# Moving the router's transposes, logits and ranks to PSUM bank F0, and moving the zero-tile DMA to the GpSimd queue

A Trainium2 kernel in raw Bass, reviewed for correctness before it was run.

## The reference

~~~python
import numpy as np
import jax
import jax.numpy as jnp
def _softmax(x, axis=-1):
    return jax.nn.softmax(x, axis=axis)
def _gelu(x):
    return jax.nn.gelu(x, approximate=True)
def _silu(x):
    return jax.nn.silu(x)
def _sigmoid(x):
    return jax.nn.sigmoid(x)
def _layernorm(x, axis=-1, eps=1e-05):
    m = jnp.mean(x, axis=axis, keepdims=True)
    v = jnp.var(x, axis=axis, keepdims=True)
    return (x - m) / jnp.sqrt(v + eps)
def _scatter_add(tgt, idx, src, axis=0):
    return tgt.at[idx].add(src)
def _segment_sum(src, seg, n):
    return jax.ops.segment_sum(src, seg, n)
kernel_name = 'mk_adaln_d1_jaxref_r8_3658cc'
def setup_inputs(seed: int=0):
    np.random.seed(seed)
    _w = jnp.asarray
    def _L0_attn_setup():
        import jax, jax.numpy as jnp
        import numpy as np
        N_HEAD = 16
        EPS = 1e-06
        def _linear_attention(q, k, v):
            B, H, D = (q.shape[1], q.shape[2], q.shape[3])
            def step(carry, qkv_t):
                S, z = carry
                qt, kt, vt = qkv_t
                S = S + kt[..., :, None] * vt[..., None, :]
                z = z + kt
                num = jnp.einsum('bhi,bhij->bhj', qt, S)
                den = jnp.sum(qt * z, axis=-1, keepdims=True)
                return ((S, z), num / (den + EPS))
            S0 = jnp.zeros((B, H, D, D), q.dtype)
            z0 = jnp.zeros((B, H, D), q.dtype)
            _, y = jax.lax.scan(step, (S0, z0), (q, k, v))
            return y
        key = jax.random.key(seed)
        k1, k2, k3 = jax.random.split(key, 3)
        B, T, C = (2, 256, 128)
        x = jax.random.normal(k1, (B, T, C), dtype=jnp.float32)
        w_attn = jax.random.normal(k2, (C, 3 * C), dtype=jnp.float32) * 0.02
        w_proj = jax.random.normal(k3, (C, C), dtype=jnp.float32) * 0.02
        return {'x': x, 'w_attn': w_attn, 'w_proj': w_proj}
    _L0_attn_in = _L0_attn_setup()
    def _L0_ffn_setup():
        import jax, jax.numpy as jnp
        import numpy as np
        D = 128
        H = 512
        E = 8
        B, N = (2, 256)
        key = jax.random.key(seed)
        ks = jax.random.split(key, 5)
        x = jax.random.normal(ks[0], (B, N, D), dtype=jnp.float32)
        W1 = jax.random.normal(ks[1], (E, D, H), dtype=jnp.float32) / np.sqrt(D)
        W2 = jax.random.normal(ks[2], (E, H, D), dtype=jnp.float32) / np.sqrt(H)
        Wg = jax.random.normal(ks[3], (D, E), dtype=jnp.float32) / np.sqrt(D)
        bg = jax.random.normal(ks[4], (E,), dtype=jnp.float32) * 0.01
        return {'x': x, 'W1': W1, 'W2': W2, 'Wg': Wg, 'bg': bg}
    _L0_ffn_in = _L0_ffn_setup()
    _L0_c = _w((lambda *s: np.random.randn(*s).astype(np.float32) * 0.05)(2, 128))
    _L0_wmod = _w((lambda *s: np.random.randn(*s).astype(np.float32) * 0.05)(128, 6 * 128) * 128 ** (-0.5))
    _d = {'L0_attn_x': _L0_attn_in['x'], 'L0_attn_w_attn': _L0_attn_in['w_attn'], 'L0_attn_w_proj': _L0_attn_in['w_proj'], 'L0_ffn_W1': _L0_ffn_in['W1'], 'L0_ffn_W2': _L0_ffn_in['W2'], 'L0_ffn_Wg': _L0_ffn_in['Wg'], 'L0_ffn_bg': _L0_ffn_in['bg'], 'L0_c': _L0_c, 'L0_wmod': _L0_wmod}
    _x0 = _d['L0_attn_x']
    _d['L0_attn_x'] = jax.random.normal(jax.random.fold_in(jax.random.key(seed), 1), (2, 2048, 128), dtype=_x0.dtype)
    del _x0
    return _d
def reference(L0_attn_x, L0_attn_w_attn, L0_attn_w_proj, L0_ffn_W1, L0_ffn_W2, L0_ffn_Wg, L0_ffn_bg, L0_c, L0_wmod):
    def _L0_attn_ref(x, w_attn, w_proj):
        import jax, jax.numpy as jnp
        import numpy as np
        N_HEAD = 16
        EPS = 1e-06
        def _linear_attention(q, k, v):
            B, H, D = (q.shape[1], q.shape[2], q.shape[3])
            def step(carry, qkv_t):
                S, z = carry
                qt, kt, vt = qkv_t
                S = S + kt[..., :, None] * vt[..., None, :]
                z = z + kt
                num = jnp.einsum('bhi,bhij->bhj', qt, S)
                den = jnp.sum(qt * z, axis=-1, keepdims=True)
                return ((S, z), num / (den + EPS))
            S0 = jnp.zeros((B, H, D, D), q.dtype)
            z0 = jnp.zeros((B, H, D), q.dtype)
            _, y = jax.lax.scan(step, (S0, z0), (q, k, v))
            return y
        B, T, C = x.shape
        H = N_HEAD
        D = C // H
        qkv = x @ w_attn
        q, k, v = jnp.split(qkv, 3, axis=-1)
        def to_tbhd(a):
            return a.reshape(B, T, H, D).transpose(1, 0, 2, 3)
        q = jax.nn.elu(to_tbhd(q)) + 1.0
        k = jax.nn.elu(to_tbhd(k)) + 1.0
        v = to_tbhd(v)
        y = _linear_attention(q, k, v)
        y = y.transpose(1, 0, 2, 3).reshape(B, T, C)
        return y @ w_proj
    def _L0_ffn_ref(x, W1, W2, Wg, bg):
        import jax, jax.numpy as jnp
        import numpy as np
        D = 128
        H = 512
        E = 8
        B, N = (2, 256)
        b, n, d = x.shape
        e = Wg.shape[1]
        xf = x.reshape(b * n, d)
        logits = xf @ Wg + bg
        one_hot = jax.nn.one_hot(jnp.argmax(logits, axis=-1), e, dtype=x.dtype)
        h = jax.nn.gelu(jnp.einsum('td,edh->eth', xf, W1), approximate=True)
        y = jnp.einsum('eth,ehd->etd', h, W2)
        out = jnp.einsum('etd,te->td', y, one_hot)
        return out.reshape(b, n, d)
    x = L0_attn_x
    mod = (_silu(L0_c) @ L0_wmod).reshape(L0_c.shape[0], 6, 1, -1)
    sa, ca, ga, sb, cb, gb = (mod[:, 0], mod[:, 1], mod[:, 2], mod[:, 3], mod[:, 4], mod[:, 5])
    ga = (2 * (ga >= 0) - 1) * jnp.maximum(jnp.abs(ga), 0.25)
    gb = (2 * (gb >= 0) - 1) * jnp.maximum(jnp.abs(gb), 0.25)
    h = _layernorm(x, axis=-1) * (1 + ca) + sa
    x = x + ga * _L0_attn_ref(h, L0_attn_w_attn, L0_attn_w_proj)
    h = _layernorm(x, axis=-1) * (1 + cb) + sb
    x = x + gb * _L0_ffn_ref(h, L0_ffn_W1, L0_ffn_W2, L0_ffn_Wg, L0_ffn_bg)
    return x
_drawn_inputs = setup_inputs
def setup_inputs(seed=0):
    import zlib
    import numpy as np
    out = dict(_drawn_inputs(seed))
    spreads = {}
    factors = {'L0_attn_w_attn': 8.0, 'L0_attn_w_proj': 8.0, 'L0_ffn_bg': 3.051}
    for name, (base, spread) in spreads.items():
        noise = np.random.default_rng([zlib.crc32(name.encode()), seed]).standard_normal(out[name].shape)
        drawn = base * np.exp(spread * noise) if base else spread * noise
        out[name] = jnp.asarray(drawn.astype(out[name].dtype))
    for name, factor in factors.items():
        out[name] = (out[name] * factor).astype(out[name].dtype)
    return out
~~~

## The kernel before

This version failed with a data race:

~~~text
PsumBankConflict: PSUM bank conflict (core 0): DVE READ(bank3) and the earlier PE WRITE(bank3) both use PSUM bank 3, partitions 0-31, and nothing orders them: the earlier instruction is PE instruction #340 and engine DVE is only synchronized with PE instructions through #336. Two engines may not access one 2048-byte PSUM bank within the same 32-partition quadrant at the same time, reads included and whether or not their bytes overlap (here partitions 0-127 on PE and 0-127 on DVE): the bank is one single-ported RAM per partition and the hardware does not arbitrate. On trn2 the NEFF runs to completion and NRT reports TRAINIUM_NC_ERROR_TYPE_PSUM_COLLISION (NRT_EXEC_COMPLETED_WITH_ERR, code 1004), a colliding read can return corrupted data and a colliding Activation or DVE write is mostly dropped; measured for every pairing of a PE write, an Activation read or write and a DVE read or write in one block, clean across quadrants and across banks. Order the two with a semaphore wait, or put them on different banks. (neuron-cc's scheduler fences such pairs, in a pass concourse does not run; Tile serializes the accesses to each PSUM bank.)
Prior Instruction I-2762 :  PE Matmult out=[dt.float32@bank3_set+384:[[512, 128], [1, 128]]] in=[dt.float32@ident_set:[[128, 128], [1, 128]], dt.float32@row_buf0_set+264:[[1056, 128], [1, 128]]] start_tensor_calc=True stop_tensor_calc=True is_transpose=True tile_size=(128, 128) tile_position=(0, 0) 
[cut]
~~~

Parts that the change does not touch are left out, as marked.

~~~python
from contextlib import ExitStack
import concourse.bass as bass
from concourse import mybir
F32 = mybir.dt.float32
I32 = mybir.dt.int32
ALU = mybir.AluOpType
ACT = mybir.ActivationFunctionType
AX = mybir.AxisListType
B, T, C = 2, 2048, 128
HEADS, HD = 16, 8
E, HID = 8, 512
P = 128
NT = B * T // P
GT = 4
G = NT // GT
L = 64
HC = HID // P
SLOT_TILES = NT + E - 1
EXPERT_TILES = NT + 1
REGION = EXPERT_TILES * P
QUADS = 4
ROW = 2 * C + 8
NO_TOKEN = 8192
RING = 4
ROUNDS = -(-SLOT_TILES // RING)
EPS = 1e-5
DEN_EPS = 1e-6
MOD_MIN = 0.25
# ... lines 29 to 38 left out
def build(nc, x, w_attn, w_proj, w1, w2, wg, bg, c, wmod, out):
    sorted_rows = nc.dram_tensor("sorted_rows", ((E * EXPERT_TILES + 1) * P, ROW), F32, kind="Internal").ap()
    with ExitStack() as ctx:
        def sb(name, shape, dt=F32):
            return ctx.enter_context(nc.sbuf_tensor(name, shape, dt))
        def sem(name):
            return ctx.enter_context(nc.semaphore(name))
# ... lines 46 to 99 left out
        qz = sb("qz", [P, GT * P])
        den = sb("den", [P, GT * HEADS])
        den_inv = sb("den_inv", [P, GT * HEADS])
        rden = [sb(f"rden{n}", [P, GT * P]) for n in range(2)]
        probs = sb("probs", [P, B, QUADS, QUADS * L])
        state = sb("state", [P, 2, B, C])
        y_n = sb("y_n", [P, 2, B, P])
        h2_t = sb("h2_t", [P, GT * P])
        logit = sb("logit", [P, GT, E])
        best = sb("best", [P, GT])
# ... lines 110 to 118 left out
        cnt = sb("cnt", [1, E])
        r_cmp = sb("r_cmp", [1, E, NT])
        tiles_e = sb("tiles_e", [1, E])
        tiles_cum = sb("tiles_cum", [1, E])
# ... lines 123 to 127 left out
        t_row_i = sb("t_row_i", [1, ROUNDS * RING], I32)
        t_code = sb("t_code", [1, ROUNDS], I32)
        slot_row = [v_m[0][:, n, 0:ROW] for n in range(RING)]
        gelu = [v_m[1][:, n, 0:HID].rearrange("p (k c) -> p k c", k=HC) for n in range(2)]
        flat_q = [q_m[n][:].rearrange("p n a t -> p (n a t)") for n in range(2)]
        y_row = [flat_q[0][:, n * C:(n + 1) * C] for n in range(RING)]
        gb_sel, y_gated, h_col = ([flat_q[1][:, (2 * i + n) * P:(2 * i + n + 1) * P] for n in range(2)]
                                  for i in range(3))
        w1_cur = [k_q[0][:, n, :] for n in range(2)]
        w2_cur = [k_q[1][:, n, :].rearrange("p (k c) -> p k c", k=HC) for n in range(2)]
        slot_token = [sb(f"slot_token{n}", [P, 1], I32) for n in range(RING)]
        gb_diff = sb("gb_diff", [P, C])
        bank = [ctx.enter_context(nc.psum_tensor(f"bank{n}", [P, 512], F32)) for n in range(8)]
        F0, F1, F2, S0, S1, ST, Y0, Y1 = bank
        score_bank, y_bank = [S0, S1], [Y0, Y1]
        LOGIT, RANK, TOTAL = (S0[:, 2 * P + i * GT * E:2 * P + (i + 1) * GT * E] for i in range(3))
        x_in = [sem(f"x_in{g}") for g in range(G)]
        c_in, wmod_in, wqkv_in, wproj_in, wgate_in, w1_in, w2_in = (
            sem(n) for n in ("c_in", "wmod_in", "wqkv_in", "wproj_in", "wgate_in", "w1_in", "w2_in"))
        consts, masks = sem("consts"), sem("masks")
        c_exp_done, c_ready, mod_mm, mod_ready = (sem(n) for n in ("c_exp_done", "c_ready", "mod_mm", "mod_ready"))
        var_ready, root_ready, norm_ready = sem("var_ready"), sem("root_ready"), sem("norm_ready")
        dve_chain, act_chain, pool_chain = sem("dve_chain"), sem("act_chain"), sem("pool_chain")
        xhat_ready, xt_mm, ht_ready = sem("xhat_ready"), sem("xt_mm"), sem("ht_ready")
        q_mm, k_mm, v_mm, kt_mm, den_mm = (sem(n) for n in ("q_mm", "k_mm", "v_mm", "kt_mm", "den_mm"))
        eq_ready, ek_ready, q_ready, k_ready, qm_ready = (
            sem(n) for n in ("eq_ready", "ek_ready", "q_ready", "k_ready", "qm_ready"))
        v_ready, kn_ready, kq_ready, qz_ready, inv_ready, inv_mm, rden_ready = (
            sem(n) for n in ("v_ready", "kn_ready", "kq_ready", "qz_ready", "inv_ready", "inv_mm", "rden_ready"))
        score_mm, probs_ready = sem("score_mm"), sem("probs_ready")
        kv_mm, state_ready, y_mm, y_ready = (sem(n) for n in ("kv_mm", "state_ready", "y_mm", "y_ready"))
        proj_mm, x1_ready = sem("proj_mm"), sem("x1_ready")
        var2_ready, guess2_ready, norm2_ready, plain_ready = (
            sem(n) for n in ("var2_ready", "guess2_ready", "norm2_ready", "plain_ready"))
        h2_ready, h2t_mm, h2t_ready, logit_mm, onehot_ready, rank_mm, slots_ready = (
            sem(n) for n in ("h2_ready", "h2t_mm", "h2t_ready", "logit_mm", "onehot_ready", "rank_mm",
                             "slots_ready"))
        scattered = [sem(f"scattered{n}") for n in range(2)]
        tails_ready, table_ready, closed = sem("tails_ready"), sem("table_ready"), sem("closed")
        row_in = [sem(f"row_in{n}") for n in range(RING)]
        row_mm, col_ready, w1c_ready, w2c_ready, up_mm, gelu_ready, down_mm, gated_ready, yrow_ready = (
# ... lines 169 to 171 left out
        def close_runs(eng, queue_experts):
            eng.wait_ge(tails_ready, 1)
            for e in queue_experts:
                row = eng.value_load(tail_i[0:1, e:e + 1], min_val=e * REGION, max_val=e * REGION + NT * P)
                eng.dma_start(sorted_rows[bass.ds(row, P)], zeros[:]).then_inc(closed, 16)
        x_v = x.rearrange("b (g s p) c -> b g p s c", s=2, p=P)
        out_rows = out.rearrange("b t c -> (b t) c")
        sorted_v = sorted_rows.rearrange("(n p) c -> n p c", p=P)
        blk = ctx.enter_context(nc.Block())
        @blk.sync
        def _(sp):
            with nc.allow_non_contiguous_dma(reason="256 values of c, by column"):
                sp.dma_start(c_col[:], c.rearrange("b c -> c b")).then_inc(c_in, 16)
            sp.dma_start(wmod_sb[:], wmod).then_inc(wmod_in, 16)
            for g in range(G):
                for b in range(B):
                    sp.dma_start(x_all[:, GT * g + 2 * b:GT * g + 2 * b + 2, :], x_v[b, g]).then_inc(x_in[g], 16)
            sp.dma_start(w1_all[:], w1.rearrange("e d h -> d e h")).then_inc(w1_in, 16)
            sp.dma_start(w2_all[:], w2.rearrange("e (k p) d -> p e k d", p=P)).then_inc(w2_in, 16)
            sp.wait_ge(pool_chain, 1)
            sp.dma_start(sorted_v[E * EXPERT_TILES], zeros[:]).then_inc(closed, 16)
            close_runs(sp, range(0, E, 2))
            sp.wait_ge(table_ready, 1)
            sp.wait_ge(closed, 16 * (E + 1))
            for n in range(2):
                sp.wait_ge(scattered[n], 16 * NT // 2 + n)
            def load(n, ring):
                tile = sp.value_load(t_row_i[0:1, n:n + 1] if isinstance(n, int) else t_row_i[0:1, bass.ds(n, 1)],
                                     min_val=0, max_val=E * EXPERT_TILES)
                wait_ge(sp, yrow_ready, n - RING + 1)
                sp.dma_start(slot_row[ring], sorted_v[bass.ds(tile, 1)].rearrange("o p c -> p (o c)")
                             ).then_inc(row_in[ring], 16)
            for ring in range(RING):
                load(ring, ring)
            with sp.Fori(1, ROUNDS - 1) as k:
                for ring in range(RING):
                    load(RING * k + ring, ring)
            for n in range(RING * (ROUNDS - 1), SLOT_TILES):
                load(n, n % RING)
            for ring in range(RING):
                sp.wait_ge(row_out[ring], 16 * len(range(ring, SLOT_TILES, RING)))
        @blk.gpsimd
        def _(pool):
            chain = Count(pool, pool_chain)
            chain.link(nc.gpsimd.memset(zeros[:], 0.0))
            chain.link(nc.gpsimd.memset(ident[:], 0.0))
            nc.gpsimd.affine_select(out=ident[:], in_=ident[:], compare_op=ALU.not_equal, fill=1.0, base=0,
                                    pattern=[[-1, P]], channel_multiplier=1).then_inc(consts, 1)
            chain.link(nc.gpsimd.memset(ones[:], 1.0))
            nc.gpsimd.affine_select(out=upper[:], in_=ones[:], compare_op=ALU.is_gt, fill=0.0, base=0,
                                    pattern=[[1, P]], channel_multiplier=-1).then_inc(consts, 1)
            bl = block[:].rearrange("p (h j) -> p h j", j=HD)
            chain.link(nc.gpsimd.affine_select(out=bl, in_=ones[:].rearrange("p (h j) -> p h j", j=HD),
                                               compare_op=ALU.is_ge, fill=0.0, base=0,
                                               pattern=[[-HD, HEADS], [0, HD]], channel_multiplier=1))
            nc.gpsimd.affine_select(out=bl, in_=bl, compare_op=ALU.is_ge, fill=0.0, base=HD - 1,
                                    pattern=[[HD, HEADS], [0, HD]], channel_multiplier=-1).then_inc(masks, 1)
            chain.link(nc.gpsimd.memset(causal[:], 1.0))
            for half in range(2):
                rows = slice(L * half, L * half + L)
                nc.gpsimd.affine_select(out=causal[rows], in_=causal[rows], compare_op=ALU.is_ge, fill=0.0, base=0,
                                        pattern=[[0, QUADS], [1, L]], channel_multiplier=-1).then_inc(masks, 1)
                pool.wait_ge(masks, 2 + half)
            for n in range(2):
                nc.gpsimd.memset(v_m[n][:], 0.0).then_inc(masks, 1)
            for n in range(2):
                nc.gpsimd.memset(k_q[n][:], 0.0).then_inc(masks, 1)
            for n in range(2):
                chain.link(nc.gpsimd.memset(row_buf[n][:, :, 2 * C:ROW], 0.0))
                meta = row_buf[n][:].rearrange("p (b s) r -> p b s r", b=B)
                chain.link(nc.gpsimd.iota(meta[:, :, :, 2 * C], pattern=[[T, B], [P, 2]],
                                          base=-NO_TOKEN - n * 2 * P, channel_multiplier=1,
                                          allow_small_or_imprecise_dtypes=True))
                chain.link(nc.gpsimd.iota(meta[:, :, :, 2 * C + 1], pattern=[[1, B], [0, 2]], base=0,
                                          channel_multiplier=0, allow_small_or_imprecise_dtypes=True))
            nc.gpsimd.iota(iota_tok[:], pattern=[[0, E], [P, NT]], base=0, channel_multiplier=0,
                           allow_small_or_imprecise_dtypes=True).then_inc(masks, 1)
            nc.gpsimd.iota(iota_tile[:], pattern=[[1, ROUNDS * RING], [0, E]], base=0, channel_multiplier=0,
# ... lines 250 to 259 left out
            def masked_q(f, par):
                there = f + 1 if isinstance(f, int) else pool.to_reg(f + 1)
                pool.wait_ge(mod_ready, 1)
                pool.wait_ge(q_ready, there)
                for a in range(QUADS):
                    last = nc.gpsimd.tensor_scalar(q_m[par][:, :, a, :], q_t[par][:].rearrange("p (n t) -> p n t", t=L),
                                                   quad_head[:, a:a + 1], None, ALU.mult)
                last.then_inc(qm_ready, 1)
            def route_root(r):
                pool.wait_ge(var2_ready, r + 1)
                nc.gpsimd.tensor_tensor(guess2[:], var2[:], minus_half[:], ALU.pow).then_inc(guess2_ready, 1)
            def route_scatter(r, par):
                there = r + 1 if isinstance(r, int) else pool.to_reg(r + 1)
                pool.wait_ge(masks, 10)
                pool.wait_ge(slots_ready, there)
                for t in range(GT):
                    pool.indirect_dma_start(sorted_rows,
                                            bass.IndirectOffsetOnAxis(ap=slot_i[par][:, t:t + 1], axis=0),
                                            row_buf[par][:, t, :], None).then_inc(scattered[par], 16)
            def step(g, par, front=True, route=True):
                if route:
                    route_root(g - 1)
# ... lines 282 to 293 left out
            def rows_out(n, ring):
                ready = n + 1 if isinstance(n, int) else pool.to_reg(n + 1)
                pool.wait_ge(scattered[0], 16 * NT // 2)
                pool.wait_ge(yrow_ready, ready)
                pool.indirect_dma_start(out_rows, bass.IndirectOffsetOnAxis(ap=slot_token[ring][:], axis=0),
                                        y_row[ring], None, bounds_check=B * T - 1, oob_is_err=False
# ... lines 300 to 306 left out
        def _(act):
# ... lines 308 to 327 left out
            def front_ht(f):
                act.wait_ge(xt_mm, f + 1)
                for b in range(B):
                    cols = slice(2 * P * b, 2 * P * b + 2 * P)
                    last = nc.scalar.activation(h_t[:, cols], F0[:, cols], ACT.Identity, bias=sa_col[:, b:b + 1],
                                                scale=ca1_col[:, b:b + 1])
                last.then_inc(ht_ready, 1)
# ... lines 335 to 343 left out
            def front_v(f, par):
                act.wait_ge(v_mm, f + 1)
                nc.scalar.activation(v_n[par][:], F0[:], ACT.Copy)
                for t in range(GT):
                    diag = v_m[par][:, t].rearrange("p (a w) -> p a w", w=P + HD)[:, :, 0:P].rearrange(
                        "p a (q r) -> p a q r", q=QUADS)[:, :, :, 0:HD]
                    last = nc.scalar.activation(diag, F0[:, t * P:(t + 1) * P].rearrange(
                        "p (q a j) -> p a q j", q=QUADS, a=QUADS), ACT.Copy)
                last.then_inc(v_ready, 1)
                act.wait_ge(k_ready, f + 1)
                for q in range(QUADS):
                    rows = slice(32 * q, 32 * q + 32)
                    last = nc.scalar.activation(k_q[par][rows, q, :], k_t[par][rows, :], ACT.Copy)
                last.then_inc(kq_ready, 1)
            def front_kn(f, par):
                act.wait_ge(kt_mm, f + 1)
                nc.scalar.activation(k_n[par][:], F1[:], ACT.Copy).then_inc(kn_ready, 1)
            def front_rden(f, par):
                act.wait_ge(inv_mm, f + 1)
                nc.scalar.activation(rden[par][:], F2[:], ACT.Copy).then_inc(rden_ready, 1)
            def route_norm(r, par):
                act.wait_ge(norm2_ready, r + 1)
                for t in range(GT):
                    last = nc.scalar.activation(row_buf[par][:, t, 0:C], row_buf[par][:, t, C:2 * C],
                                                ACT.Identity, bias=shift2[:, t:t + 1], scale=rstd2[:, t:t + 1])
                last.then_inc(plain_ready, 1)
            def route_turned(r):
                act.wait_ge(h2t_mm, r + 1)
                for half in range(2):
                    last = nc.scalar.activation(h2_t[:, 2 * P * half:2 * P * half + 2 * P],
                                                score_bank[half][:, 2 * P:4 * P], ACT.Copy)
                last.then_inc(h2t_ready, 1)
            def step(g, par, chain, front=True, norm=True, route=True):
                f, fpar = g + 1, 1 - par
                if front:
                    front_ht(f)
                    front_exp(f, chain)
                    front_v(f, fpar)
                if norm:
                    front_norm(f + 1)
                if route:
                    route_norm(g - 1, 1 - par)
                    route_turned(g - 1)
                if front:
                    front_kn(f, fpar)
                    front_rden(f, fpar)
            front_norm(0)
# ... lines 391 to 395 left out
            front_rden(0, 0)
            step(0, 0, chain, route=False)
            before = chain.n
            with act.Fori(0, G // 2 - 2) as k:
# ... lines 400 to 402 left out
            step(G - 3, 1, chain)
            step(G - 2, 0, chain, norm=False)
            step(G - 1, 1, None, front=False, norm=False)
            route_norm(G - 1, 1)
            route_turned(G - 1)
            close_runs(act, range(1, E, 2))
            def column(n, par):
                wait_ge(act, up_mm, n - 1)
                act.wait_ge(row_mm, n + 1)
                nc.scalar.activation(h_col[par], [F0, F1][par][:, 0:P], ACT.Copy).then_inc(col_ready, 1)
            def hidden(n, par):
                wait_ge(act, down_mm, n - 1)
                act.wait_ge(up_mm, n + 1)
                nc.scalar.activation(gelu[par], [S0, S1][par][:].rearrange("p (k c) -> p k c", k=HC), ACT.Gelu_apprx_tanh).then_inc(gelu_ready, 1)
            def experts(k, edge):
                for j in range(RING):
# ... lines 419 to 430 left out
        def _(dve):
            V = nc.vector
# ... lines 433 to 459 left out
            for b in range(B):
                last = V.tensor_copy(mod_bc[:, b].rearrange("p k c -> p (k c)"), [S0, S1][b][:])
                last.then_inc(probs_ready, 1)
            dve.wait_ge(probs_ready, 2)
# ... lines 464 to 473 left out
                V.tensor_scalar(gate_s[:, b], gate_s[:, b], 2.0, -1.0, ALU.mult, ALU.add)
            chain.link(last)
            chain.link(V.tensor_scalar(gate_a[:], gate_a[:], MOD_MIN, None, ALU.max))
            for b in range(B):
                last = V.tensor_tensor(mod_bc[:, b, 0:4:3, :], gate_a[:, b], gate_s[:, b], ALU.mult)
            chain.link(last)
            dve.wait_ge(wproj_in, 16)
            for b in range(B):
                V.tensor_tensor(wproj_b[:, b], wproj[:], mod_bc[:, b, 0], ALU.mult)
            dve.wait_ge(masks, 1)
            V.tensor_reduce(quad_head[:], block[:].rearrange("p (q a j) -> p a q j", q=QUADS, a=QUADS)[:, :, :, 0],
                            AX.X, ALU.add).then_inc(mod_ready, 1)
            V.tensor_tensor(gb_diff[:], mod_bc[:, 1, 3], mod_bc[:, 0, 3], ALU.subtract)
            V.memset(den[:, 0:1], 0.0).then_inc(y_ready, 2)
            V.memset(den[:, 1:2], 0.0).then_inc(x1_ready, 1)
            V.memset(den[:, 2:3], 0.0).then_inc(scattered[1], 1)
            for g in range(G):
                dve.wait_ge(x_in[g], 32)
                for t in range(GT):
                    last = V.bn_stats(stats[:, GT * g + t, :], x_all[:, GT * g + t, :])
            chain.link(last)
            spread(stats, mean, diff, var, chain).then_inc(var_ready, 1)
            dve.wait_ge(root_ready, 1)
            chain.link(V.reciprocal(root[:], root[:]))
            chain.link(newton(rstd, root, diff, var, chain))
            V.scalar_tensor_tensor(out=shift[:], in0=mean[:], scalar=-1.0, in1=rstd[:], op0=ALU.mult,
                                   op1=ALU.mult).then_inc(norm_ready, 1)
            dve.wait_ge(masks, 3)
            def front_elu(f, par):
                dve.wait_ge(eq_ready, f + 1)
                V.scalar_tensor_tensor(out=q_t[par][:], in0=F1[:], scalar=0.0, in1=exp_q[:], op0=ALU.max,
                                       op1=ALU.add).then_inc(q_ready, 1)
                dve.wait_ge(ek_ready, f + 1)
                V.scalar_tensor_tensor(out=k_t[par][:], in0=F2[:], scalar=0.0, in1=exp_k[:], op0=ALU.max,
                                       op1=ALU.add).then_inc(k_ready, 1)
            def front_z(f, par, chain, first=False):
                dve.wait_ge(k_ready, f + 1)
                for b in range(B):
                    cols = slice(2 * P * b, 2 * P * b + 2 * P)
                    start = 0.0 if first else z_t[1 - par][:, 2 * P * b + 2 * P - 1:2 * P * b + 2 * P]
                    last = V.tensor_tensor_scan(z_t[par][:, cols], ones[:, 0:1].broadcast_to([P, 2 * P]),
                                                k_t[par][:, cols], start, ALU.mult, ALU.add)
                chain.link(last)
                V.tensor_tensor(qz[:], z_t[par][:], q_t[par][:], ALU.mult).then_inc(qz_ready, 1)
            def front_rden(f, par, chain):
                dve.wait_ge(den_mm, f + 1)
                chain.link(V.tensor_scalar(den[:], F2[:, 0:GT * HEADS], DEN_EPS, None, ALU.add))
                chain.link(V.reciprocal(den_inv[:], den[:]))
                V.tensor_copy(qz[:].rearrange("p (n j) -> p n j", j=HD),
                              den_inv[:].unsqueeze(2).broadcast_to([P, GT * HEADS, HD])).then_inc(inv_ready, 1)
            def core_probs(g, s, b):
                dve.wait_ge(y_mm, 1 + 4 * g + 2 * s)
                for q in range(QUADS):
                    dve.wait_ge(score_mm, 16 * g + 8 * s + 4 * b + q + 1)
                    V.tensor_tensor(probs[:, b, q, :], score_bank[q % 2][:, 0:QUADS * L],
                                    causal[:].rearrange("p a t -> p (a t)"), ALU.mult).then_inc(probs_ready, 1)
            def core_state(g, u):
                dve.wait_ge(kv_mm, 4 * g + u + 1)
                V.tensor_tensor(state[:, u % 2], ST[:, 0:2 * P].rearrange("p (b c) -> p b c", b=B),
                                block[:].unsqueeze(1).broadcast_to([P, B, P]), ALU.mult).then_inc(state_ready, 1)
            def core_y(g, par, u):
                s, half = u // 2, u % 2
                if u == 0:
                    dve.wait_ge(rden_ready, g + 1)
                dve.wait_ge(y_mm, 4 * g + u + 2)
                r = rden[par][:].rearrange("p (b s h t) -> p b s h t", b=B, s=2, h=2)[:, :, s, half, :]
                V.tensor_tensor(y_n[:, s, :, L * half:L * half + L],
                                y_bank[half][:, 0:2 * L].rearrange("p (b t) -> p b t", b=B), r,
                                ALU.mult).then_inc(y_ready, 1)
            def core_x1(g, par, turn):
                if par:
                    dve.wait_ge(scattered[1], 16 * GT * (turn) + 1)
                elif not isinstance(g, int) or g:
                    dve.wait_ge(scattered[0], 16 * GT * turn)
                if not isinstance(g, int) or g:
                    V.tensor_scalar(row_buf[par][:, :, 2 * C], row_buf[par][:, :, 2 * C], 4.0 * P, None, ALU.add)
                dve.wait_ge(proj_mm, g + 1)
                V.tensor_tensor(row_buf[par][:, :, C:2 * C], x_all[:, bass.ds(GT * g, GT), :],
                                F0[:].rearrange("p (t c) -> p t c", t=GT), ALU.add).then_inc(x1_ready, 1)
            def route_stats(r, par, chain):
                dve.wait_ge(x1_ready, r + 2)
                for t in range(GT):
                    last = V.bn_stats(stats2[:, t, :], row_buf[par][:, t, C:2 * C])
                if not isinstance(r, int) or r:
                    dve.wait_ge(plain_ready, r)
                chain.link(last)
                spread(stats2, mean2, diff2, var2, chain).then_inc(var2_ready, 1)
# ... lines 561 to 565 left out
            def route_modulate(r, par, chain):
                dve.wait_ge(plain_ready, r + 1)
                h2 = row_buf[par][:, :, 0:C].rearrange("p (b s) c -> p b s c", b=B)
                chain.link(V.tensor_tensor(h2, h2, mod_bc[:, :, 2, :].unsqueeze(2).broadcast_to([P, B, 2, C]),
                                           ALU.mult))
                V.tensor_tensor(h2, h2, mod_bc[:, :, 1, :].unsqueeze(2).broadcast_to([P, B, 2, C]),
                                ALU.add).then_inc(h2_ready, 1)
            def route_argmax(r, chain):
                dve.wait_ge(logit_mm, r + 1)
                chain.link(V.tensor_tensor(logit[:], LOGIT.rearrange("p (n e) -> p n e", e=E),
                                           bg_bc[:].unsqueeze(1).broadcast_to([P, GT, E]), ALU.add))
                chain.link(V.tensor_reduce(best[:], logit[:], AX.X, ALU.max))
# ... lines 578 to 583 left out
            def route_slots(r, par, chain):
                dve.wait_ge(rank_mm, r + 1)
                chain.link(V.tensor_copy(counts[:, :, 1:GT + 1], TOTAL.rearrange("p (n e) -> p e n", e=E)))
                chain.link(V.tensor_tensor_scan(place[:].rearrange("p e n -> p (e n)"),
                                                carry[:].rearrange("p e n -> p (e n)"),
                                                counts[:].rearrange("p e n -> p (e n)"), 0.0, ALU.mult, ALU.add))
                V.tensor_copy(counts[:, :, 0:1], place[:, :, GT:GT + 1])
                chain.link(V.tensor_tensor(pick_row[:], RANK.rearrange("p (n e) -> p n e", e=E),
                                           place[:, :, 0:GT].rearrange("p e n -> p n e"), ALU.add))
                chain.link(V.tensor_tensor(pick_row[:], pick_row[:], onehot[:], ALU.mult))
                chain.link(V.tensor_reduce(slot_f[:], pick_row[:], AX.X, ALU.add))
                V.tensor_copy(slot_i[par][:], slot_f[:]).then_inc(slots_ready, 1)
            LINKS = 3 + 4 + 1 + 5 + 5 + 1 + 2
            def step(g, par, turn, chain, front=True, route=True):
                f, fpar = g + 1, 1 - par
                n = chain.n
# ... lines 600 to 715 left out
        def _(pe):
# ... lines 717 to 724 left out
            for b in range(B):
                mm([S0, S1][b][:], c_bc[:, b, :], wmod_sb[:, 2 * C:6 * C], start=True, stop=True)
            pe.wait_ge(pool_chain, 1)
            mm(ST[:, 0:2 * P], zeros[:, 0:P], zeros[:, 0:2 * P], start=True, stop=True).then_inc(kv_mm, 1)
            mm(ST[:, 0:P], zeros[:, 0:P], zeros[:, 0:P], start=False, stop=True,
               skip_group_check=True).then_inc(y_mm, 1)
# ... lines 731 to 733 left out
            def front_x(f):
                pe.wait_ge(xhat_ready, f + 1)
                pe.wait_ge(v_ready, f)
                if not isinstance(f, int) or f >= 1:
                    pe.wait_ge(x1_ready, f)
# ... lines 739 to 762 left out
            def front_inv(f):
                pe.wait_ge(inv_ready, f + 1)
                for t in range(GT):
                    last = nc.tensor.transpose(F2[:, t * P:(t + 1) * P], qz[:, t * P:(t + 1) * P], ident[:])
                last.then_inc(inv_mm, 1)
            def core_scores(g, par, s, b):
# ... lines 769 to 772 left out
                for q in range(QUADS):
                    pe.wait_ge(probs_ready, 16 * g + 8 * s + 4 * b + q + 1)
                    for half in range(2):
                        tok = t * P + half * L
                        last = mm(score_bank[q % 2][L * half:L * half + L, 0:QUADS * L], k_q[par][:, q, tok:tok + L],
                                  q_m[par][:, 2 * t + half].rearrange("p a t -> p (a t)"), start=True, stop=True)
                    last.then_inc(score_mm, 1)
            def core_across(g, par, u):
                s, half = u // 2, u % 2
                pe.wait_ge(state_ready, 4 * g + u + 1)
                pe.wait_ge(y_ready, 4 * g + u + 1)
                for b in range(B):
                    tok = (2 * b + s) * P + half * L
                    mm(y_bank[half][:, b * L:b * L + L], state[:, half, b, :], q_t[par][:, tok:tok + L],
                       start=(b == 0), stop=False, skip_group_check=True)
                if u == 0:
                    pe.wait_ge(kn_ready, g + 1)
                    pe.wait_ge(v_ready, g + 1)
                rows = slice(L * half, L * half + L)
                for b in range(B):
                    last = mm(ST[:, b * P:(b + 1) * P], k_n[par][rows, 2 * b + s, :], v_n[par][rows, 2 * b + s, :],
                              start=False, stop=True, skip_group_check=True)
                last.then_inc(kv_mm, 1)
            def core_within(g, par, u):
                s, half = u // 2, u % 2
                masked = 2 + 16 * g + 8 * s + 8
                masked = masked if isinstance(masked, int) else pe.to_reg(masked)
                pe.wait_ge(masks, 5)
                pe.wait_ge(probs_ready, masked)
                rows = slice(L * half, L * half + L)
                for b in range(B):
                    for a in range(QUADS):
                        for q in range(QUADS):
                            last = mm(y_bank[half][32 * q:32 * q + 32, b * L:b * L + L],
                                      v_m[par][rows, 2 * b + s, C * a + 32 * q:C * a + 32 * q + 32],
                                      probs[rows, b, q, a * L:a * L + L], start=False, stop=(a == QUADS - 1),
                                      skip_group_check=True)
                last.then_inc(y_mm, 1)
            def core_proj(g, front):
                pe.wait_ge(v_ready, g + 2 if front else g + 1)
                pe.wait_ge(y_ready, 2 + 4 * g + 4)
                for t in range(GT):
                    last = mm(F0[:, t * P:(t + 1) * P], y_n[:, t % 2, t // 2, :], wproj_b[:, t // 2, :],
                              start=True, stop=True)
                last.then_inc(proj_mm, 1)
            def route_turn(r, par):
                pe.wait_ge(h2_ready, r + 1)
                pe.wait_ge(slots_ready, r)
                for t in range(GT):
                    last = nc.tensor.transpose(score_bank[t // 2][:, 2 * P + t % 2 * P:2 * P + (t % 2 + 1) * P],
                                               row_buf[par][:, t, 0:C], ident[:])
                last.then_inc(h2t_mm, 1)
            def route_logits(r):
                pe.wait_ge(h2t_ready, r + 1)
                for t in range(GT):
                    last = mm(LOGIT[:, t * E:(t + 1) * E], h2_t[:, t * P:(t + 1) * P], wg_sb[:],
                              start=True, stop=True)
                last.then_inc(logit_mm, 1)
            def route_rank(r):
                pe.wait_ge(onehot_ready, r + 1)
                hot = onehot[:].rearrange("p n e -> p (n e)")
                mm(RANK, upper[:], hot, start=True, stop=True)
                mm(TOTAL, ones[:], hot, start=True, stop=True).then_inc(rank_mm, 1)
            def step(g, par, front=True, route=True):
                f, fpar = g + 1, 1 - par
                core_across(g, par, 0)
                core_scores(g, par, 0, 1)
                if front:
                    front_x(f)
                core_within(g, par, 0)
                if front:
                    front_qkv(f)
                core_across(g, par, 1)
                core_within(g, par, 1)
                core_scores(g, par, 1, 0)
                if route:
                    route_turn(g - 1, 1 - par)
                if front:
                    front_kt(f, fpar)
                core_across(g, par, 2)
                if route:
                    route_logits(g - 1)
                core_scores(g, par, 1, 1)
                if front:
                    front_den(f)
                core_within(g, par, 2)
                if route:
                    route_rank(g - 1)
                core_across(g, par, 3)
                if front:
                    front_inv(f)
                core_within(g, par, 3)
                if front:
                    core_scores(f, fpar, 0, 0)
                core_proj(g, front)
            front_x(0)
            front_qkv(0)
            front_kt(0, 0)
            front_den(0)
            front_inv(0)
            core_scores(0, 0, 0, 0)
            step(0, 0, route=False)
            with pe.Fori(0, G // 2 - 1) as k:
                step(2 * k + 1, 1)
                step(2 * k + 2, 0)
            step(G - 1, 1, front=False)
            route_turn(G - 1, 1)
            route_logits(G - 1)
            route_rank(G - 1)
            pe.wait_ge(slots_ready, G)
            def expert_turn(n, ring, k):
                pe.wait_ge(row_in[ring], 16 * k + 16)
                wait_ge(pe, col_ready, n - 1)
                nc.tensor.transpose([F0, F1][ring % 2][:, 0:P], slot_row[ring][:, 0:C], ident[:]).then_inc(row_mm, 1)
            def expert_up(n, par):
                pe.wait_ge(w1c_ready, n + 1)
                pe.wait_ge(col_ready, n + 1)
                wait_ge(pe, gelu_ready, n - 1)
                for j in range(HC):
                    last = mm([S0, S1][par][:, j * P:(j + 1) * P], w1_cur[par][:, j * P:(j + 1) * P], h_col[par],
                              start=True, stop=True)
                last.then_inc(up_mm, 1)
# ... lines 895 to 918 left out
_INS = ['L0_attn_x', 'L0_attn_w_attn', 'L0_attn_w_proj', 'L0_ffn_W1', 'L0_ffn_W2', 'L0_ffn_Wg', 'L0_ffn_bg', 'L0_c',
        'L0_wmod']
_OUTS = [((2, 2048, 128), 'float32')]
def kernel(**inputs):
# ... lines 923 to 928 left out
    for name in _INS:
        a = _np.ascontiguousarray(inputs[name])
        arrays[f"in_{name}_dram"] = a
        args.append(nc.dram_tensor(f"in_{name}_dram", a.shape, _mybir.dt.from_np(a.dtype), kind="ExternalInput").ap())
    for i, (shape, dtype) in enumerate(_OUTS):
        dt = _mybir.dt.from_np(_np.dtype(dtype))
        args.append(nc.dram_tensor(f"out_{i}_dram", shape, dt, kind="ExternalOutput").ap())
# ... lines 936 to 940 left out
~~~

## The change

The router shared bank S0 with the attention scores, so its PE writes could meet VectorE reads of scores. The new version gives it bank F0 in the interval between the read of v and the output projection, and orders each hand-over with `v_ready`, `h2t_ready`, `onehot_ready` and `slots_ready`. One ScalarE copy now evacuates all four transposed tiles. The DMA that zeroes the spare tile moves to the GpSimd queue, and its 16 increments on `scattered[1]` replace the increment of 1 that a VectorE memset used to give.

~~~diff
--- before.py
+++ after.py
@@ -139,9 +139,9 @@
         gb_diff = sb("gb_diff", [P, C])
         bank = [ctx.enter_context(nc.psum_tensor(f"bank{n}", [P, 512], F32)) for n in range(8)]
         F0, F1, F2, S0, S1, ST, Y0, Y1 = bank
         score_bank, y_bank = [S0, S1], [Y0, Y1]
-        LOGIT, RANK, TOTAL = (S0[:, 2 * P + i * GT * E:2 * P + (i + 1) * GT * E] for i in range(3))
+        LOGIT, RANK, TOTAL = (F0[:, i * GT * E:(i + 1) * GT * E] for i in range(3))
         x_in = [sem(f"x_in{g}") for g in range(G)]
         c_in, wmod_in, wqkv_in, wproj_in, wgate_in, w1_in, w2_in = (
             sem(n) for n in ("c_in", "wmod_in", "wqkv_in", "wproj_in", "wgate_in", "w1_in", "w2_in"))
         consts, masks = sem("consts"), sem("masks")
@@ -187,15 +187,13 @@
                 for b in range(B):
                     sp.dma_start(x_all[:, GT * g + 2 * b:GT * g + 2 * b + 2, :], x_v[b, g]).then_inc(x_in[g], 16)
             sp.dma_start(w1_all[:], w1.rearrange("e d h -> d e h")).then_inc(w1_in, 16)
             sp.dma_start(w2_all[:], w2.rearrange("e (k p) d -> p e k d", p=P)).then_inc(w2_in, 16)
-            sp.wait_ge(pool_chain, 1)
-            sp.dma_start(sorted_v[E * EXPERT_TILES], zeros[:]).then_inc(closed, 16)
             close_runs(sp, range(0, E, 2))
             sp.wait_ge(table_ready, 1)
-            sp.wait_ge(closed, 16 * (E + 1))
+            sp.wait_ge(closed, 16 * E)
             for n in range(2):
-                sp.wait_ge(scattered[n], 16 * NT // 2 + n)
+                sp.wait_ge(scattered[n], 16 * (NT // 2 + n))
             def load(n, ring):
                 tile = sp.value_load(t_row_i[0:1, n:n + 1] if isinstance(n, int) else t_row_i[0:1, bass.ds(n, 1)],
                                      min_val=0, max_val=E * EXPERT_TILES)
                 wait_ge(sp, yrow_ready, n - RING + 1)
@@ -213,8 +211,9 @@
         @blk.gpsimd
         def _(pool):
             chain = Count(pool, pool_chain)
             chain.link(nc.gpsimd.memset(zeros[:], 0.0))
+            pool.dma_start(sorted_v[E * EXPERT_TILES], zeros[:]).then_inc(scattered[1], 16)
             chain.link(nc.gpsimd.memset(ident[:], 0.0))
             nc.gpsimd.affine_select(out=ident[:], in_=ident[:], compare_op=ALU.not_equal, fill=1.0, base=0,
                                     pattern=[[-1, P]], channel_multiplier=1).then_inc(consts, 1)
             chain.link(nc.gpsimd.memset(ones[:], 1.0))
@@ -368,12 +367,9 @@
                                                 ACT.Identity, bias=shift2[:, t:t + 1], scale=rstd2[:, t:t + 1])
                 last.then_inc(plain_ready, 1)
             def route_turned(r):
                 act.wait_ge(h2t_mm, r + 1)
-                for half in range(2):
-                    last = nc.scalar.activation(h2_t[:, 2 * P * half:2 * P * half + 2 * P],
-                                                score_bank[half][:, 2 * P:4 * P], ACT.Copy)
-                last.then_inc(h2t_ready, 1)
+                nc.scalar.activation(h2_t[:], F0[:], ACT.Copy).then_inc(h2t_ready, 1)
             def step(g, par, chain, front=True, norm=True, route=True):
                 f, fpar = g + 1, 1 - par
                 if front:
                     front_ht(f)
@@ -485,9 +481,8 @@
                             AX.X, ALU.add).then_inc(mod_ready, 1)
             V.tensor_tensor(gb_diff[:], mod_bc[:, 1, 3], mod_bc[:, 0, 3], ALU.subtract)
             V.memset(den[:, 0:1], 0.0).then_inc(y_ready, 2)
             V.memset(den[:, 1:2], 0.0).then_inc(x1_ready, 1)
-            V.memset(den[:, 2:3], 0.0).then_inc(scattered[1], 1)
             for g in range(G):
                 dve.wait_ge(x_in[g], 32)
                 for t in range(GT):
                     last = V.bn_stats(stats[:, GT * g + t, :], x_all[:, GT * g + t, :])
@@ -541,9 +536,9 @@
                                 y_bank[half][:, 0:2 * L].rearrange("p (b t) -> p b t", b=B), r,
                                 ALU.mult).then_inc(y_ready, 1)
             def core_x1(g, par, turn):
                 if par:
-                    dve.wait_ge(scattered[1], 16 * GT * (turn) + 1)
+                    dve.wait_ge(scattered[1], 16 * GT * turn + 16)
                 elif not isinstance(g, int) or g:
                     dve.wait_ge(scattered[0], 16 * GT * turn)
                 if not isinstance(g, int) or g:
                     V.tensor_scalar(row_buf[par][:, :, 2 * C], row_buf[par][:, :, 2 * C], 4.0 * P, None, ALU.add)
@@ -807,21 +802,24 @@
                                       v_m[par][rows, 2 * b + s, C * a + 32 * q:C * a + 32 * q + 32],
                                       probs[rows, b, q, a * L:a * L + L], start=False, stop=(a == QUADS - 1),
                                       skip_group_check=True)
                 last.then_inc(y_mm, 1)
-            def core_proj(g, front):
-                pe.wait_ge(v_ready, g + 2 if front else g + 1)
+            def core_proj(g, front, route):
+                if route:
+                    pe.wait_ge(slots_ready, g)
+                elif front:
+                    pe.wait_ge(v_ready, g + 2)
                 pe.wait_ge(y_ready, 2 + 4 * g + 4)
                 for t in range(GT):
                     last = mm(F0[:, t * P:(t + 1) * P], y_n[:, t % 2, t // 2, :], wproj_b[:, t // 2, :],
                               start=True, stop=True)
                 last.then_inc(proj_mm, 1)
-            def route_turn(r, par):
+            def route_turn(r, par, front=False):
                 pe.wait_ge(h2_ready, r + 1)
-                pe.wait_ge(slots_ready, r)
-                for t in range(GT):
-                    last = nc.tensor.transpose(score_bank[t // 2][:, 2 * P + t % 2 * P:2 * P + (t % 2 + 1) * P],
-                                               row_buf[par][:, t, 0:C], ident[:])
+                if front:
+                    pe.wait_ge(v_ready, r + 3)
+                for t in range(GT):
+                    last = nc.tensor.transpose(F0[:, t * P:(t + 1) * P], row_buf[par][:, t, 0:C], ident[:])
                 last.then_inc(h2t_mm, 1)
             def route_logits(r):
                 pe.wait_ge(h2t_ready, r + 1)
                 for t in range(GT):
@@ -845,9 +843,9 @@
                 core_across(g, par, 1)
                 core_within(g, par, 1)
                 core_scores(g, par, 1, 0)
                 if route:
-                    route_turn(g - 1, 1 - par)
+                    route_turn(g - 1, 1 - par, front)
                 if front:
                     front_kt(f, fpar)
                 core_across(g, par, 2)
                 if route:
@@ -863,9 +861,9 @@
                     front_inv(f)
                 core_within(g, par, 3)
                 if front:
                     core_scores(f, fpar, 0, 0)
-                core_proj(g, front)
+                core_proj(g, front, route)
             front_x(0)
             front_qkv(0)
             front_kt(0, 0)
             front_den(0)
~~~

## The check

The check is the build for the chip, then a run in the instruction-level simulator with its race detector on. The run must end, and the outputs must be finite and agree with the reference within bounds. The ways it can end:

A. it passes
B. a data race: two accesses to the same memory (SBUF, PSUM or DRAM) that nothing orders, a PSUM bank conflict among them
C. a semaphore race: a wait that different increments can meet, or an increment or clear that is not ordered with a wait and can change what the wait sees
D. deadlock or hang: instructions wait on each other for ever, whether the build finds the cycle, the simulator stops, or the run times out
E. NaN or inf turns up in an output or on the way
F. wrong values: finite, but they differ from the reference by more than the check allows
G. a read of memory that was never written or still holds another tile's data, or an access out of bounds
H. the build refuses the kernel: no space, an operand or instruction that the hardware rules do not allow, or a check of the builder such as low-precision accumulation
I. the chip stops the program with an error

## The review, before the run

**Old conflict.** `route_turn` wrote S0 while VectorE still had scores of `core_scores(g, par, 1, 0)` to read there. Disjoint columns do not help, since the Trainium skill's PSUM page says two engines collide per bank and 32-partition quadrant. All router PSUM traffic now sits in F0. S0 and S1 hold only scores in the loop. Score number i waits for `probs_ready` i+1. The two initial increments make that mean read i-2 is done, so this is safe.

**F0 through step g, with f = g+1.**
- `front_x(f)` waits for `x1_ready` f. One initial increment plus `core_x1(0..g-1)` gives g+1, so the projection read is over.
- v(f) goes to F0 and ScalarE reads it in `front_v`. `route_turn(g-1)` waits for `v_ready` r+3 = g+2, which is `front_v(f)` finished.
- `route_turned` reads F0 after `h2t_mm`. `route_logits` waits for `h2t_ready` g.
- `route_argmax` reads LOGIT in a chained instruction. `route_rank` waits for `onehot_ready` g.
- `route_slots` reads TOTAL and RANK in chained instructions before raising `slots_ready` to g. `core_proj(g)` waits for `slots_ready` g.
- Between `route_turn` and `core_proj`, PE writes only F1, F2, S, Y and ST outside the router.

**Edges.**
- Step 0 has no route, so `core_proj` waits for `v_ready` 2, and `front_v(1)` is done.
- Step G-1 has no front. `h2_ready` G-1 follows `core_x1(G-2)` on VectorE, so F0 is free.
- The final `route_turn(G-1, 1)` waits for `h2_ready` G, which follows `core_x1(G-1)`. Its dropped `slots_ready` wait is covered by `core_proj(G-1)`.
- The expert phase starts after `pe.wait_ge(slots_ready, G)`.

**Layout.** LOGIT, RANK and TOTAL take columns 0-31, 32-63 and 64-95. Every matmul there has `start=True, stop=True`, so cleared written-bits harm no open group. `h2_t` keeps tile t at column t*P.

**`scattered[1]`.** The zero DMA gives 16, and four groups of four scatters give 256.
- SP waits for 16*(16+1) = 272, which also covers the zero tile before any load.
- For g = 1, 3, 5, 7 VectorE waits for 16, 80, 144, 208. Each value is the full sum issued so far, because scatter g needs `slots_ready` g+1, which follows that wait. No later increment can stand in for a missing one.
- `scattered[0]` still ends at 256.

**`closed`.** Four DMAs from SP and four from ScalarE give 128 = 16*E. The count matches.

**`zeros`.** The Pool DMA follows a linked memset. SP lost its `pool_chain` wait, but `tails_ready` comes after routing. Routing depends on Pool's later `masks` and `qm_ready` increments, and Pool issues those only after the linked memset. `close_runs` on ScalarE shows no other protection.

**Row metadata.** `core_x1(1)` updates `row_buf[1]` column 2C after Pool's iotas. The chain runs through `qm_ready`, `score_mm` and `core_probs`, not through `scattered`. The removed memset of `den[:, 2:3]` carried no needed data, since `front_rden` writes all of `den`.

**Least trusted place.** `core_proj(g)` now needs `route_slots(g-1)`, while `core_x1(g)` needs `proj_mm` g+1. If VectorE's step ran `core_x1(g)` before `route_slots(g-1)`, the two engines would wait on each other in step 1. That body is left out. PE issues `route_rank` well before `core_proj`, so the natural VectorE order has slots first, but no shown line proves it. The `v_ready` wait adds no cycle: `h2_ready` g already needs `route_norm`, which ScalarE runs after `front_v(f)`.

The earlier run stopped in step 1. Logits, scatter, the later loop trips and the expert phase were therefore not exercised by that run, and some of that code is hidden. A near-tie in the argmax is a small numeric risk.

Chances: A 0.64, B 0.12, C 0.04, D 0.09, E 0.01, F 0.05, G 0.02, H 0.02, I 0.01.

Forecast: A

## The result

The version passed the check.

## Why

**The old conflict and what removes it.** The tool message names a PE transpose into `bank3_set+384` reading `row_buf0_set+264`. Bank 3 is `S0`, and the offsets are tile t = 1 of the old `route_turn`.

VectorE was synchronised with PE only through #336, against #340 for the transpose. Suppose that numbering counts array instructions only. Counting back from t = 1, #339 is tile 0, #337 and #338 are the score pair for q = 3, and #335 and #336 are the pair for q = 2, which lies in `S0`. VectorE was then free to read that score while PE transposed into the same bank. This count fits the code, but the message cuts off the VectorE instruction.

The new code takes the router out of `S0` and `S1`. Scores there still alternate under `pe.wait_ge(probs_ready, 16 * g + 8 * s + 4 * b + q + 1)`, which with the two initial increments covers the read two scores back. Had LOGIT, RANK and TOTAL stayed in `S0`, their reads and the next scores would still have shared a bank.

**`F0` at the transposes.** `F0` holds v(g+1) until ScalarE has copied it. `pe.wait_ge(v_ready, r + 3)` is `v_ready` g+2, raised by the last read of `F0` in `front_v(g+1)`. It is a second guard: `h2_ready` g already follows `route_norm(g - 1)` through `plain_ready`, and ScalarE runs that after the copy in `front_v(g+1)`.

In the last step no front runs. There `h2_ready` G-1 follows `x1_ready` G, so VectorE has read the previous projection.

**`F0` inside the router.** LOGIT lies over transposed tile 0. `pe.wait_ge(h2t_ready, r + 1)` orders the ScalarE copy before the logits. `onehot_ready` orders the logit read before the ranks. All these matmuls use `start=True`, so cleared written-bits harm no open sum.

**`F0` at the projection.** `pe.wait_ge(slots_ready, g)` means `route_slots(g - 1)` has read TOTAL and RANK. The old `v_ready` wait says nothing about those reads. Whether the `y_ready` wait would have covered them depends on VectorE's step body, which is cut. Step 0 has no router, and there `v_ready` 2 covers the copy of v(1).

The same wait lets `route_turn` drop its own `slots_ready` wait. The projection of the step before has already made it.

**Counts.**
- `scattered[1]` gets 16 from the zero DMA and 4 × 4 × 16 = 256 from the odd groups, so 272. SP waits for 16 × (16 + 1) = 272. A wait left at 257 could have been met with part of the last DMA outstanding.
- `closed` gets 8 × 16 = 128. The old wait for 144 would never have been met once the zero DMA left that semaphore.

**What the evidence does not settle.** VectorE's step body is cut, so the place of `core_x1(g)` after `route_slots(g - 1)` cannot be read. The run ended, so no cycle exists there. The definition of `Count` is also cut, so the order of the `zeros` memset before the Pool DMA rests on `chain.link` and on the clean race check. Why the author of the counts had VectorE wait on the zero DMA before group 1 is not shown. No variant with one of these waits removed was run.

## On a chip

The Trainium skill's ScalarE page measures table error in the activations, up to 165 ULP for exp, so a token whose two best logits nearly tie could be routed differently on a chip than in the reference. Timing on the chip is not shown by any run. The bank ordering rests on semaphores and on each engine's program order, not on timing.

## The review in hindsight

The forecast was right. The deciding step was following `F0` through one step with f = g+1, turning each wait into the read it proves done: "`route_turn(g-1)` waits for `v_ready` r+3 = g+2" and "`core_proj(g)` waits for `slots_ready` g". Checking step 0, step G-1 and the trailing router calls separately closed the places where the new `front` and `route` arguments drop a wait.

The doubt over `core_proj(g)` and `core_x1(g)` was a fair one. VectorE's order inside its step is left out, and only the finished run settles it.

"The earlier run stopped in step 1" was stated without a count, but the message supports it. `row_buf0` says that the routed group is even, so the step is odd. If the PE numbers count instructions as run, #340 is too low for step 3: `core_scores`, `core_across` and `core_within` alone issue 176 matmuls a step, 528 in the three steps before it. A further use of that message was to count the PE numbers back from #340 to #336, which points at the q = 2 score in `S0` as the read left unordered.

## What to carry to other kernels

When a PSUM bank is shared by several stages, list its holders in PE order and check that each new writer waits for the last reader of the holder before it; disjoint columns are no protection, as the tool message states. Repeat the list for steps where a flag drops a stage, because the wait that covered it may go too. When a DMA moves to another semaphore, recount every wait on both semaphores: the Trainium skill's DMA page says only the full 16 means that the data has landed.
